# A change to a kernel

A Trainium2 kernel in raw Bass. Each change is traced through the code before it is run; then its result is given, and at the end why.

## The inputs

From the reference program:

~~~python
kernel_name = 'mk_adaln_ffn_d1_seqx_r4_7b7b92'
~~~

The reference program's inputs, by name, type and shape:

~~~text
x: float32 [8, 256, 1024]
itok_B_3_7: int32 [8]
L0_cond_weight: float32 [8, 1024, 1024]
L0_ffn_base_W: float32 [1024, 1024]
L0_ffn_base_b: float32 [1024]
L0_ffn_router_W: float32 [15, 1024]
L0_ffn_router_b: float32 [15]
L0_ffn_A: float32 [8, 16, 1024]
L0_ffn_B: float32 [8, 1024, 16]
L0_ffn_expert_map: int32 [15]
~~~

## The kernel

This version passes the check below.

~~~python
from contextlib import ExitStack
import concourse.bass as bass
from concourse import mybir
F32 = mybir.dt.float32
F32R = mybir.dt.float32r
I32 = mybir.dt.int32
ALU = mybir.AluOpType
ACT = mybir.ActivationFunctionType
AX = mybir.AxisListType
P = 128
W_SLOTS = 4
F32_CHUNKS = 1
LORA_SCALE = 32.0 / 16.0
WARM_UP = 13
MARK = 3.0e38
SBUF_FROM, SBUF_TO = 16512, 229344
B00, B10, B11, T1, T2, T4, T3 = range(7)
S1, S2, S3 = range(3)
def adaln_ffn_kernel(nc, xT, x, ids, wT, a_t, base_t, b_t, router_t, base_b, router_b, expert_map, out):
    NB, _, KC, T = xT.shape
    OC = wT.shape[1]
    D = KC * P
    NT = T // P
    ER = b_t.shape[0]
    NR = expert_map.shape[0]
    E = (NR + 1) // 2
    R = ER // E
    AR = ER + NR + 1
    KH = KC // 2
    NP = 96
    NH = (D - NP) // 2
    PL = AR + NP
    DH = D // 2
    HALF = NP // 2
    N1, PLAIN, N2 = slice(0, NH), slice(NH, NH + NP), slice(NH + NP, D)
    H1, H2 = slice(0, DH), slice(DH, D)
    AT1, AT2 = slice(0, NH), slice(HALF, DH)
    assert 2 * PL <= 512 and DH <= 512 and OC == 2 * KH and NT == 2 and NB >= 4
    ORDER = [o for j in range(KH) for o in (j, j + KH)]
    PLAIN_ORDER = [*range(KH - 1), *range(KH, KC - 1), KH - 1, KC - 1]
    PIECES = 2
    KP = KC // PIECES
    with ExitStack() as ctx:
        def sem(name):
            return ctx.enter_context(nc.semaphore(name))
        spot = [SBUF_FROM]
        def sb(name, shape, dt=F32, over=None):
            size = 4
            for n in shape[1:]:
                size *= n
            offset = spot[0] if over is None else over
            if over is None:
                spot[0] += (size + 31) // 32 * 32
                assert spot[0] <= SBUF_TO, (name, spot[0])
            return nc.alloc_sbuf_tensor_at(name, shape, dt, offset=offset)
        def split_pair(name, shape):
            hi = sb(name + "_hi", shape, F32R)
            at = spot[0]
            lo = sb(name + "_lo", shape, F32R)
            return sb(name + "_raw", shape, F32, over=at), hi, lo
        at_w = spot[0]
        w_raw, w_hi, w_lo = split_pair("w", [P, W_SLOTS, KC, P])
        s_hi = sb("s_hi", [P, 3, KH, P], F32R, over=at_w + 2 * 4 * KC * P)
        s_lo = sb("s_lo", [P, 3, KH, P], F32R, over=at_w + (W_SLOTS + 2) * 4 * KC * P)
        at_x = spot[0]
        x_split = sb("x_split", [P, KC, 2, T], F32R)
        x_raw = sb("x_raw", [P, KC, 2, T], over=at_x)
        at_pl = spot[0]
        pl_split = sb("pl_split", [P, KC, 2, PL], F32R)
        pl_hi, pl_lo = pl_split[:, :, 0, :], pl_split[:, :, 1, :]
        pl_raw = sb("pl_raw", [P, KC, 2, PL], over=at_pl)[:, :, 1, :]
        at_st = spot[0]
        st_raw, st_hi, st_lo = split_pair("st", [P, KH, 7, NH])
        hi_raw = sb("hi_raw", [P, KH, 7, NH], over=at_st)
        at_b = spot[0]
        b_split = sb("b_split", [P, 2, D], F32R)
        b_hi, b_lo = b_split[:, 0, :], b_split[:, 1, :]
        b_raw = sb("b_raw", [P, D], over=at_b + 4 * D)
        a_raw = sb("a_raw", [P, KC, ER], over=at_b)
        y_hi = sb("y_hi", [P, KC, T], F32R)
        at_y = spot[0]
        y_lo = sb("y_lo", [P, KC, T], F32R)
        y_sum = sb("y_sum", [P, KC, T], over=at_y)
        s4_tmp = sb("s4_tmp", [P, KC, T], over=at_y - 4 * KC * T)
        bias = sb("bias", [P, D])
        at_res = spot[0]
        res = sb("res", [P, NT, D])
        x0_raw = sb("x0_raw", [P, KC, T], over=at_res)
        early_raw = [sb(f"early_raw{i}", [P, KC, P], over=at_st + i * 4 * 7 * NH) for i in range(OC - W_SLOTS)]
        at_hwt = spot[0]
        hwt_hi = sb("hwt_hi", [P, NT, P], F32R)
        hwt_lo = sb("hwt_lo", [P, NT, P], F32R)
        hw = sb("hw", [P, NT, ER], over=at_hwt)
        by_expert = sb("by_expert", [P, NT, E, NR], over=at_hwt + 4 * NT * P)
        router_raw = sb("router_raw", [P, KC, NR], over=at_hwt)
        ident = sb("ident", [P, P])
        ids_sb = sb("ids_sb", [1, NB], I32)
        router_bias = sb("router_bias", [P, NR])
        at_maps = spot[0]
        map_i = sb("map_i", [P, NR], I32, over=at_maps)
        map_f = sb("map_f", [P, NR], over=at_maps + 64)
        logits = sb("logits", [P, NT, NR])
        expert_mask = sb("expert_mask", [P, E, NR])
        at_shift = spot[0]
        shift = sb("shift", [P, NT, NR])
        picked = sb("picked", [P, NT, NR], over=at_shift)
        row_max = sb("row_max", [P, NT])
        prob = sb("prob", [P, NT, NR])
        row_sum = sb("row_sum", [P, NT])
        inv_sum = sb("inv_sum", [P, NT])
        top8 = sb("top8", [P, NT, 8])
        marked = sb("marked", [P, NT, NR])
        gate = sb("gate", [P, NT, E])
        gate_n = sb("gate_n", [P, NT, E])
        ar_sum = sb("ar_sum", [P, NT, AR])
        def bank(name, shape):
            return ctx.enter_context(nc.psum_tensor(name, shape, F32))
        y_ps = bank("y_ps", [P, 2, 512])
        pl_ps = bank("pl_ps", [P, NT, 512])
        x_ps = bank("x_ps", [P, 512])
        s_ps = bank("s_ps", [P, 3, 512])
        z_ps, w_ps, v_ps = (s_ps[:, i, :] for i in range(3))
        ids_in = sem("ids_in")
        x0_in = sem("x0_in")
        w0_in = sem("w0_in")
        x_in = [sem(f"x_in{h}") for h in range(2)]
        w_in = [sem(f"w_in{s}") for s in range(W_SLOTS)]
        early_in = [sem(f"early_in{i}") for i in range(OC - W_SLOTS)]
        ar_in = sem("ar_in")
        pl_in = [sem(f"pl_in{h}") for h in range(2)]
        r00_in = sem("r00_in")
        r01_in = sem("r01_in")
        r10_in = sem("r10_in")
        r11_in = sem("r11_in")
        b_in = sem("b_in")
        small_in = sem("small_in")
        bias_in = sem("bias_in")
        res_in = [sem(f"res_in{t}") for t in range(NT)]
        stored = [sem(f"stored{t}") for t in range(NT)]
        stored_first = [sem(f"stored_first{t}") for t in range(NT)]
        x0_hi_done = sem("x0_hi_done")
        x0_lo_done = sem("x0_lo_done")
        x_hi_done = sem("x_hi_done")
        x_lo_done = sem("x_lo_done")
        w_hi_done = sem("w_hi_done")
        w_lo_done = sem("w_lo_done")
        ar_hi_done = sem("ar_hi_done")
        ar_lo_done = sem("ar_lo_done")
        pl_hi_done = sem("pl_hi_done")
        pl_lo_done = sem("pl_lo_done")
        blocks_hi_done = sem("blocks_hi_done")
        blocks_lo_done = sem("blocks_lo_done")
        t1_done = sem("t1_done")
        t2_in = sem("t2_in")
        t3_in = sem("t3_in")
        t4_in = sem("t4_in")
        t1_hi_done = sem("t1_hi_done")
        t2_hi_done = sem("t2_hi_done")
        t3_hi_done = sem("t3_hi_done")
        t4_hi_done = sem("t4_hi_done")
        t_lo_done = sem("t_lo_done")
        b_hi_done = sem("b_hi_done")
        b_lo_done = sem("b_lo_done")
        pad_done = sem("pad_done")
        ident_done = sem("ident_done")
        y_ps_done = sem("y_ps_done")
        y_part_done = sem("y_part_done")
        y_sum_done = sem("y_sum_done")
        y_hi_done = sem("y_hi_done")
        y_lo_done = sem("y_lo_done")
        s1_done = sem("s1_done")
        s_done = sem("s_done")
        s_hi_done = sem("s_hi_done")
        s_lo_done = sem("s_lo_done")
        s4_part_done = sem("s4_part_done")
        s4_done = sem("s4_done")
        s4_hi_done = sem("s4_hi_done")
        s4_lo_done = sem("s4_lo_done")
        ar_done = sem("ar_done")
        ar_part_done = sem("ar_part_done")
        ar_sum_done = sem("ar_sum_done")
        p1_done = sem("p1_done")
        p1_added = sem("p1_added")
        shifted = sem("shifted")
        exp_done = sem("exp_done")
        hw_done = sem("hw_done")
        hwt_done = sem("hwt_done")
        hwt_hi_done = sem("hwt_hi_done")
        hwt_lo_done = sem("hwt_lo_done")
        x_ps_done = sem("x_ps_done")
        z_ps_done = sem("z_ps_done")
        w_ps_done = sem("w_ps_done")
        v_ps_done = sem("v_ps_done")
        x_added = sem("x_added")
        z_added = sem("z_added")
        w_added = sem("w_added")
        v_added = sem("v_added")
        pl_part_added = sem("pl_part_added")
        pl_added = sem("pl_added")
        res_biased = sem("res_biased")
        chain_done = sem("chain_done")
        gate_done = sem("gate_done")
        mask_done = sem("mask_done")
        block = ctx.enter_context(nc.Block())
        def w_uses(b, c):
            if isinstance(b, int) and b == 0:
                return 1
            return (OC // W_SLOTS) * b + c // W_SLOTS - (1 if c % W_SLOTS == 0 else 0)
        def split(b, c):
            return OC * b + c - F32_CHUNKS + 1
        def pair(j):
            return slice(j, j + KH + 1, KH)
        def x_adds(b, i):
            return 4 * b + i - 3
        def z_adds(b, i):
            return 2 * b + i - 1
        @block.sync
        def _(sp):
            sp.dma_start(ids_sb[:, :], ids).then_inc(ids_in, 16)
            def adapter(b):
                return sp.value_load(ids_sb[0:1, bass.ds(b, 1)], min_val=0, max_val=wT.shape[0] - 1)
            def load_w(a, c):
                sp.dma_start(w_raw[:, c % W_SLOTS, :, :],
                             wT[bass.ds(a, 1), ORDER[c]].rearrange("a p k o -> (a p) k o")).then_inc(w_in[c % W_SLOTS], 16)
            def load_x(b, first=False):
                for h in range(2):
                    k = slice(h * KH, (h + 1) * KH)
                    src = xT[b, :, k, :] if first else xT[bass.ds(b, 1), :, k, :].rearrange("b p k t -> (b p) k t")
                    sp.dma_start(x_raw[:, k, 1, :], src).then_inc(x_in[h], 16)
            def load_plain(h):
                k = slice(h * KH, (h + 1) * KH)
                sp.dma_start(pl_raw[:, k, AR:PL], base_t[:, k, PLAIN]).then_inc(pl_in[h], 16)
            def load_block(dst, half, cols, landed):
                sp.dma_start(dst, base_t[:, half * KH:(half + 1) * KH, cols]).then_inc(landed, 16)
            def load_res(b, t, first=False):
                if not first:
                    if isinstance(b, int) and b == 1:
                        sp.wait_ge(stored_first[t], 16)
                    else:
                        sp.wait_ge(stored[t], 16 * (b - 1))
                sp.dma_start(res[:, t, :], x[b, t * P:(t + 1) * P, :] if first else
                             x[bass.ds(b, 1), t * P:(t + 1) * P, :].rearrange("b p d -> (b p) d")).then_inc(res_in[t], 16)
            def store(b, t, cols):
                dst = out[b, t * P:(t + 1) * P, cols] if isinstance(b, int) else \
                    out[bass.ds(b, 1), t * P:(t + 1) * P, cols].rearrange("b p d -> (b p) d")
                sp.dma_start(dst, res[:, t, cols]).then_inc(stored[t], 16)
            def store_element(b, last=False):
                sp.wait_ge(z_added, z_adds(b, 2))
                store(b, 0, slice(0, D))
                if last:
                    sp.wait_ge(v_added, b + 1)
                    store(b, 1, H2)
                sp.wait_ge(x_added, x_adds(b, 4))
                store(b, 1, H1 if last else slice(0, D))
            def stage1_loads(b, this, nxt, last=False):
                for c in range(OC):
                    if c + W_SLOTS < OC or (not last and c < W_SLOTS + 2):
                        sp.wait_ge(y_ps_done, OC * b + c + 1)
                        load_w(this if c + W_SLOTS < OC else nxt, (c + W_SLOTS) % OC)
                    if c in (3, 4):
                        load_res(b, c - 3)
            def stage2_moves(b, nxt):
                sp.wait_ge(y_ps_done, OC * b + OC)
                load_x(b + 1)
                sp.wait_ge(w_ps_done, b + 1)
                for c in (2, 3):
                    load_w(nxt, c)
                store_element(b)
            sp.wait_ge(ids_in, 16)
            id0 = adapter(0)
            sp.dma_start(w_raw[:, 0, :, :], wT[bass.ds(id0, 1), 0].rearrange("a p k o -> (a p) k o")).then_inc(w0_in, 16)
            for c in range(1, W_SLOTS):
                load_w(id0, c)
            for i in range(OC - W_SLOTS):
                sp.dma_start(early_raw[i][:, :, :], wT[bass.ds(id0, 1), ORDER[W_SLOTS + i]].rearrange("a p k o -> (a p) k o")).then_inc(early_in[i], 16)
            sp.dma_start(a_raw[:, :, :], a_t).then_inc(ar_in, 16)
            sp.dma_start(router_raw[:, :, :], router_t).then_inc(ar_in, 16)
            for h in range(2):
                load_plain(h)
            load_block(hi_raw[:, :, T4, :], 0, N1, r00_in)
            load_block(hi_raw[:, :, T3, :], 0, N2, r01_in)
            load_block(st_raw[:, :, T4, :], 1, N1, r10_in)
            load_block(st_raw[:, :, T3, :], 1, N2, r11_in)
            for src, dst in ((expert_map, map_i), (router_b, router_bias)):
                sp.dma_start(dst[:, :], src.rearrange("(a n) -> a n", a=1).to_broadcast([P, src.shape[0]])).then_inc(small_in, 16)
            sp.dma_start(b_raw[:, :], b_t).then_inc(b_in, 16)
            sp.dma_start(bias[:, :], base_b.rearrange("(a n) -> a n", a=1).to_broadcast([P, D])).then_inc(bias_in, 16)
            sp.wait_ge(y_ps_done, F32_CHUNKS)
            sp.wait_ge(x0_lo_done, PIECES)
            for t in range(NT):
                load_res(0, t, first=True)
            id1 = adapter(1)
            for c in range(W_SLOTS):
                sp.wait_ge(y_ps_done, W_SLOTS + c + 1)
                load_w(id1, c)
            load_x(1, first=True)
            id2 = adapter(2)
            stage1_loads(1, id1, id2)
            with sp.Fori(1, NB - 2) as b:
                nxt, after = adapter(b + 1), adapter(b + 2)
                stage2_moves(b, nxt)
                stage1_loads(b + 1, nxt, after)
            final = adapter(NB - 1)
            stage2_moves(NB - 2, final)
            stage1_loads(NB - 1, final, None, last=True)
            store_element(NB - 1, last=True)
            sp.wait_ge(stored[0], 16 * (NB - 1))
            sp.wait_ge(stored[1], 16 * NB)
        @block.scalar
        def _(act):
            def evacuate(b, c):
                act.wait_ge(y_ps_done, OC * b + c + 1)
                nc.scalar.copy(y_sum[:, ORDER[c], :], y_ps[:, c % 2, T:2 * T]).then_inc(y_part_done, 1)
            def make_y_hi(b, j):
                act.wait_ge(y_sum_done, OC * b + 2 * j + 2)
                nc.scalar.copy(y_hi[:, pair(j), :], y_sum[:, pair(j), :]).then_inc(y_hi_done, 1)
            def adapter_hi(b, c):
                act.wait_ge(w_in[c % W_SLOTS], 16 * w_uses(b, c))
                nc.scalar.copy(w_hi[:, c % W_SLOTS, :, :], w_raw[:, c % W_SLOTS, :, :]).then_inc(w_hi_done, 1)
            def early_hi(c):
                act.wait_ge(early_in[c - W_SLOTS], 16)
                if c - W_SLOTS >= F32_CHUNKS:
                    act.wait_ge(y_ps_done, c - W_SLOTS + 1)
                nc.scalar.copy(w_hi[:, c % W_SLOTS, :, :], early_raw[c - W_SLOTS][:, :, :]).then_inc(w_hi_done, 1)
            def sums_hi(b):
                act.wait_ge(s_done, KH * b)
                nc.scalar.copy(s_hi[:, :, :, :], s_ps[:, :, :].rearrange("p s (j t) -> p s j t", t=P)).then_inc(s_hi_done, 1)
            def ar_part(b):
                act.wait_ge(ar_done, 2 * b + 2)
                nc.scalar.copy(ar_sum[:, :, :], pl_ps[:, :, PL:PL + AR]).then_inc(ar_part_done, 1)
            def make_x_hi(b):
                for h in range(2):
                    k = slice(h * KH, (h + 1) * KH)
                    act.wait_ge(x_in[h], 16 * b)
                    nc.scalar.copy(x_split[:, k, 0, :], x_raw[:, k, 1, :]).then_inc(x_hi_done, 1)
            def fourth_hi(b):
                act.wait_ge(s4_done, b)
                nc.scalar.copy(y_hi[:, 0:KH, P:T], y_sum[:, 0:KH, P:T]).then_inc(s4_hi_done, 1)
            def exponential(b):
                act.wait_ge(shifted, b + 1)
                nc.scalar.activation(prob[:, :, :], shift[:, :, :], ACT.Exp).then_inc(exp_done, 1)
            def make_hwt_hi(b):
                act.wait_ge(hwt_done, b + 1)
                nc.scalar.copy(hwt_hi[:, :, :], v_ps[:, 0:T].rearrange("p (t n) -> p t n", n=P)).then_inc(hwt_hi_done, 1)
            def ar_hi():
                act.wait_ge(ar_in, 32)
                nc.scalar.copy(pl_hi[:, :, 0:ER], a_raw[:, :, :]).then_inc(ar_hi_done, 1)
                nc.scalar.copy(pl_hi[:, :, ER:ER + NR], router_raw[:, :, :]).then_inc(ar_hi_done, 1)
            def plain_hi(h):
                k = slice(h * KH, (h + 1) * KH)
                act.wait_ge(pl_in[h], 16)
                nc.scalar.copy(pl_hi[:, k, AR:PL], pl_raw[:, k, AR:PL]).then_inc(pl_hi_done, 1)
            def block_hi(block_of, src):
                nc.scalar.copy(st_hi[:, :, block_of, :], src).then_inc(blocks_hi_done, 1)
            def element(b, last=False):
                for c in range(OC):
                    if not last or c + 2 < OC:
                        adapter_hi(b, c + 2)
                    evacuate(b, c)
                    if c % 2:
                        make_y_hi(b, c // 2)
                    if isinstance(b, int) and b == 1 and c == 6:
                        act.wait_ge(t4_in, 16)
                        nc.scalar.copy(st_hi[:, :, T4, :], st_raw[:, :, T4, :]).then_inc(t4_hi_done, 1)
                sums_hi(b)
                if isinstance(b, int) and b == 1:
                    act.wait_ge(t3_in, 16)
                    nc.scalar.copy(st_hi[:, :, T3, :], st_raw[:, :, T3, :]).then_inc(t3_hi_done, 1)
                ar_part(b)
                exponential(b)
                if not last:
                    make_x_hi(b + 1)
                make_hwt_hi(b)
                fourth_hi(b)
            act.dma_start(x0_raw[:, :, :], xT[0]).then_inc(x0_in, 16)
            for j in range(PIECES):
                k = slice(j * KP, (j + 1) * KP)
                act.wait_ge(x0_in, 16)
                nc.scalar.copy(x_split[:, k, 0, :], x0_raw[:, k, :]).then_inc(x0_hi_done, 1)
            for c in range(F32_CHUNKS, W_SLOTS):
                adapter_hi(0, c)
            for c in range(W_SLOTS, W_SLOTS + F32_CHUNKS):
                early_hi(c)
            for c in range(OC):
                if c >= F32_CHUNKS:
                    evacuate(0, c)
                if c % 2:
                    make_y_hi(0, c // 2)
                if F32_CHUNKS <= c < OC - W_SLOTS:
                    early_hi(c + W_SLOTS)
                if c == 4:
                    ar_hi()
                if c in (5, 6):
                    plain_hi(c - 5)
                if c == 6:
                    act.wait_ge(r00_in, 16)
                    act.wait_ge(w_lo_done, split(0, OC - 1))
                    block_hi(B00, hi_raw[:, :, T4, :])
            act.wait_ge(r10_in, 16)
            block_hi(B10, st_raw[:, :, T4, :])
            ar_part(0)
            act.wait_ge(t1_done, 1)
            nc.scalar.copy(st_hi[:, :, T1, :], st_raw[:, :, T2, :]).then_inc(t1_hi_done, 1)
            act.wait_ge(r11_in, 16)
            block_hi(B11, st_raw[:, :, T3, :])
            exponential(0)
            act.wait_ge(b_in, 16)
            act.wait_ge(ar_lo_done, 2)
            nc.scalar.copy(b_hi[:, :], b_raw[:, :]).then_inc(b_hi_done, 1)
            make_x_hi(1)
            make_hwt_hi(0)
            for c in (OC, OC + 1):
                adapter_hi(0, c)
            act.wait_ge(t2_in, 16)
            nc.scalar.copy(st_hi[:, :, T2, :], st_raw[:, :, T2, :]).then_inc(t2_hi_done, 1)
            element(1)
            with act.Fori(2, NB - 1) as b:
                element(b)
            element(NB - 1, last=True)
        @block.vector
        def _(dve):
            def adapter_lo(b, c):
                s = c % W_SLOTS
                dve.wait_ge(w_hi_done, split(b, c))
                nc.vector.tensor_tensor(w_lo[:, s, :, :], w_raw[:, s, :, :], w_hi[:, s, :, :], ALU.subtract).then_inc(w_lo_done, 1)
            def early_lo(c):
                dve.wait_ge(w_hi_done, split(0, c))
                dve.wait_ge(y_ps_done, c - W_SLOTS + 1)
                nc.vector.tensor_tensor(w_lo[:, c % W_SLOTS, :, :], early_raw[c - W_SLOTS][:, :, :], w_hi[:, c % W_SLOTS, :, :],
                                        ALU.subtract).then_inc(w_lo_done, 1)
            def make_x_lo(b):
                for h in range(2):
                    k = slice(h * KH, (h + 1) * KH)
                    dve.wait_ge(x_hi_done, 2 * (b - 1) + h + 1)
                    nc.vector.tensor_tensor(x_split[:, k, 1, :], x_raw[:, k, 1, :], x_split[:, k, 0, :],
                                            ALU.subtract).then_inc(x_lo_done, 1)
            def make_y_sum(b, c):
                dve.wait_ge(y_part_done, split(b, c))
                o = ORDER[c]
                nc.vector.tensor_tensor(y_sum[:, o, :], y_ps[:, c % 2, 0:T], y_sum[:, o, :], ALU.add).then_inc(y_sum_done, 1)
            def make_y_lo(b, j):
                dve.wait_ge(y_hi_done, KH * b + j + 1)
                nc.vector.tensor_tensor(y_lo[:, pair(j), :], y_sum[:, pair(j), :], y_hi[:, pair(j), :],
                                        ALU.subtract).then_inc(y_lo_done, 1)
            def sums(b, j):
                y00, y10, y11 = y_sum[:, j, 0:P], y_sum[:, j, P:T], y_sum[:, j + KH, P:T]
                s1, s2, s3 = (s_ps[:, i, j * P:(j + 1) * P] for i in (S1, S2, S3))
                dve.wait_ge(y_sum_done, OC * b + 2 * j + 2)
                nc.vector.tensor_tensor(s1, y10, y11, ALU.subtract).then_inc(s1_done, 1)
                nc.vector.tensor_tensor(s3, y00, y10, ALU.subtract)
                dve.wait_ge(s1_done, KH * (b - 1) + j + 1)
                nc.vector.tensor_tensor(s2, s1, y00, ALU.subtract).then_inc(s_done, 1)
            def sums_lo(b):
                dve.wait_ge(s_hi_done, b)
                nc.vector.tensor_tensor(s_lo[:, :, :, :], s_ps[:, :, :].rearrange("p s (j t) -> p s j t", t=P), s_hi[:, :, :, :],
                                        ALU.subtract).then_inc(s_lo_done, 1)
            def fourth(b):
                dve.wait_ge(ar_done, 2 * b + 1)
                dve.wait_ge(s_lo_done, b)
                nc.vector.tensor_tensor(y_sum[:, 0:KH, P:T], y_hi[:, KH:KC, 0:P], s_hi[:, S2, :, :], ALU.add).then_inc(s4_part_done, 1)
                nc.vector.tensor_tensor(s4_tmp[:, 0:KH, P:T], y_lo[:, KH:KC, 0:P], s_lo[:, S2, :, :], ALU.add).then_inc(s4_part_done, 1)
                dve.wait_ge(s4_part_done, 2 * b)
                nc.vector.tensor_tensor(y_sum[:, 0:KH, P:T], y_sum[:, 0:KH, P:T], s4_tmp[:, 0:KH, P:T], ALU.add).then_inc(s4_done, 1)
            def fourth_lo(b):
                dve.wait_ge(s4_hi_done, b)
                nc.vector.tensor_tensor(y_lo[:, 0:KH, P:T], y_sum[:, 0:KH, P:T], y_hi[:, 0:KH, P:T], ALU.subtract).then_inc(s4_lo_done, 1)
            def per_tile(ap, n):
                return ap.rearrange("p (t n) -> p t n", t=1).to_broadcast([P, NT, n])
            def routing_logits(b):
                at = 11 * b
                if isinstance(b, int) and b == 0:
                    dve.wait_ge(mask_done, 1 + E)
                    dve.wait_ge(small_in, 32)
                dve.wait_ge(ar_part_done, b + 1)
                nc.vector.tensor_tensor(ar_sum[:, :, :], pl_ps[:, :, 0:AR], ar_sum[:, :, :], ALU.add).then_inc(ar_sum_done, 1)
                dve.wait_ge(ar_sum_done, b + 1)
                nc.vector.tensor_tensor(logits[:, :, :], ar_sum[:, :, ER:ER + NR], per_tile(router_bias[:, :], NR),
                                        ALU.add).then_inc(chain_done, 1)
                dve.wait_ge(chain_done, at + 1)
                nc.vector.tensor_reduce(row_max[:, :], logits[:, :, :], AX.X, ALU.max).then_inc(chain_done, 1)
                for t in range(NT):
                    nc.vector.max(top8[:, t, :], logits[:, t, :]).then_inc(chain_done, 1)
                dve.wait_ge(chain_done, at + 4)
                nc.vector.tensor_tensor(shift[:, :, :], logits[:, :, :],
                                        row_max[:, :].rearrange("p (t n) -> p t n", n=1).to_broadcast([P, NT, NR]),
                                        ALU.subtract).then_inc(shifted, 1)
                for t in range(NT):
                    nc.vector.match_replace(marked[:, t, :], top8[:, t, :], logits[:, t, :], MARK).then_inc(chain_done, 1)
            def routing_gates(b):
                at = 11 * b
                dve.wait_ge(exp_done, b + 1)
                nc.vector.tensor_reduce(row_sum[:, :], prob[:, :, :], AX.X, ALU.add).then_inc(chain_done, 1)
                dve.wait_ge(chain_done, at + 6)
                for t in range(NT):
                    nc.vector.scalar_tensor_tensor(out=picked[:, t, :], in0=marked[:, t, :], scalar=row_max[:, t:t + 1],
                                                   in1=prob[:, t, :], op0=ALU.is_gt, op1=ALU.mult).then_inc(chain_done, 1)
                dve.wait_ge(chain_done, at + 9)
                nc.vector.tensor_tensor(by_expert[:, :, :, :],
                                        picked[:, :, :].rearrange("p t (e n) -> p t e n", e=1).to_broadcast([P, NT, E, NR]),
                                        expert_mask[:, :, :].rearrange("p (t e) n -> p t e n", t=1).to_broadcast([P, NT, E, NR]),
                                        ALU.mult).then_inc(chain_done, 1)
                nc.vector.reciprocal(inv_sum[:, :], row_sum[:, :]).then_inc(chain_done, 1)
                dve.wait_ge(chain_done, at + 10)
                nc.vector.tensor_reduce(gate[:, :, :], by_expert[:, :, :, :], AX.X, ALU.add).then_inc(gate_done, 1)
                dve.wait_ge(gate_done, 2 * b + 1)
                dve.wait_ge(chain_done, at + 11)
                nc.vector.scalar_tensor_tensor(out=gate_n[:, :, :], in0=gate[:, :, :], scalar=LORA_SCALE,
                                               in1=inv_sum[:, :].rearrange("p (t n) -> p t n", n=1).to_broadcast([P, NT, E]),
                                               op0=ALU.mult, op1=ALU.mult).then_inc(gate_done, 1)
                dve.wait_ge(gate_done, 2 * b + 2)
                nc.vector.tensor_tensor(hw[:, :, :].rearrange("p t (e r) -> p t e r", e=E),
                                        ar_sum[:, :, 0:ER].rearrange("p t (e r) -> p t e r", e=E),
                                        gate_n[:, :, :].rearrange("p t (e r) -> p t e r", r=1).to_broadcast([P, NT, E, R]),
                                        ALU.mult).then_inc(hw_done, 1)
            def make_hwt_lo(b):
                dve.wait_ge(hwt_hi_done, b + 1)
                nc.vector.tensor_tensor(hwt_lo[:, :, :], v_ps[:, 0:T].rearrange("p (t n) -> p t n", n=P), hwt_hi[:, :, :],
                                        ALU.subtract).then_inc(hwt_lo_done, 1)
            def add_bias(b, t):
                dve.wait_ge(res_in[t], 16 * (b + 1))
                nc.vector.tensor_tensor(res[:, t, :], res[:, t, :], bias[:, :], ALU.add).then_inc(res_biased, 1)
            def add(t, cols, ps):
                return nc.vector.tensor_tensor(res[:, t, cols], ps, res[:, t, cols], ALU.add)
            def take(t, cols, ps):
                return nc.vector.tensor_tensor(res[:, t, cols], res[:, t, cols], ps, ALU.subtract)
            def add_plain(b):
                dve.wait_ge(ar_done, 2 * b + 2)
                nc.vector.tensor_tensor(res[:, :, PLAIN], pl_ps[:, :, AR:PL], res[:, :, PLAIN], ALU.add).then_inc(pl_part_added, 1)
                dve.wait_ge(pl_part_added, b + 1)
                nc.vector.tensor_tensor(res[:, :, PLAIN], pl_ps[:, :, PL + AR:2 * PL], res[:, :, PLAIN], ALU.add).then_inc(pl_added, 1)
            def stage2(b, last):
                second = isinstance(b, int) and b == 1
                dve.wait_ge(res_biased, 2 * b + 2)
                dve.wait_ge(x_ps_done, x_adds(b, 1))
                add(0, N1, x_ps[:, AT1]).then_inc(x_added, 1)
                routing_gates(b)
                dve.wait_ge(z_ps_done, z_adds(b, 1))
                add(1, N2, z_ps[:, AT2]).then_inc(z_added, 1)
                if second:
                    t3_lo()
                else:
                    fourth(b)
                dve.wait_ge(x_ps_done, x_adds(b, 2))
                take(0, N2, x_ps[:, AT1]).then_inc(x_added, 1)
                make_hwt_lo(b)
                if second:
                    fourth(b)
                fourth_lo(b)
                if not last and not second:
                    make_x_lo(b + 1)
                dve.wait_ge(x_ps_done, x_adds(b, 3))
                dve.wait_ge(z_added, z_adds(b, 1))
                take(1, N2, x_ps[:, AT1]).then_inc(x_added, 1)
                if second:
                    t4_lo()
                    make_x_lo(b + 1)
                add_plain(b)
                dve.wait_ge(pl_added, b + 1)
                dve.wait_ge(w_ps_done, b + 1)
                dve.wait_ge(x_added, x_adds(b, 1))
                add(0, H1, w_ps[:, 0:DH]).then_inc(w_added, 1)
                dve.wait_ge(z_ps_done, z_adds(b, 2))
                dve.wait_ge(x_added, x_adds(b, 2))
                add(0, H2, z_ps[:, 0:DH]).then_inc(z_added, 1)
                dve.wait_ge(v_ps_done, b + 1)
                dve.wait_ge(x_added, x_adds(b, 3))
                add(1, H2, v_ps[:, 0:DH]).then_inc(v_added, 1)
                dve.wait_ge(x_ps_done, x_adds(b, 4))
                add(1, H1, x_ps[:, 0:DH]).then_inc(x_added, 1)
            def ar_lo():
                dve.wait_ge(ar_hi_done, 2)
                nc.vector.tensor_tensor(pl_lo[:, :, 0:ER], a_raw[:, :, :], pl_hi[:, :, 0:ER], ALU.subtract).then_inc(ar_lo_done, 1)
                nc.vector.tensor_tensor(pl_lo[:, :, ER:ER + NR], router_raw[:, :, :], pl_hi[:, :, ER:ER + NR],
                                        ALU.subtract).then_inc(ar_lo_done, 1)
            def plain_lo(h):
                k = slice(h * KH, (h + 1) * KH)
                dve.wait_ge(pl_hi_done, h + 1)
                nc.vector.tensor_tensor(pl_lo[:, k, AR:PL], pl_raw[:, k, AR:PL], pl_hi[:, k, AR:PL], ALU.subtract).then_inc(pl_lo_done, 1)
            def block_lo(n, block_of, src):
                dve.wait_ge(blocks_hi_done, n)
                nc.vector.tensor_tensor(st_lo[:, :, block_of, :], src, st_hi[:, :, block_of, :], ALU.subtract).then_inc(blocks_lo_done, 1)
            r00, r01 = hi_raw[:, :, T4, :], hi_raw[:, :, T3, :]
            r10, r11 = st_raw[:, :, T4, :], st_raw[:, :, T3, :]
            r_t1 = st_raw[:, :, T2, :]
            def block_sum_1():
                dve.wait_ge(r00_in, 16)
                dve.wait_ge(r01_in, 16)
                nc.vector.tensor_tensor(r_t1, r01, r00, ALU.add).then_inc(t1_done, 1)
            def t1_lo():
                dve.wait_ge(t1_hi_done, 1)
                nc.vector.tensor_tensor(st_lo[:, :, T1, :], r_t1, st_hi[:, :, T1, :], ALU.subtract).then_inc(t_lo_done, 1)
            def t2_lo():
                dve.wait_ge(t2_hi_done, 1)
                dve.wait_ge(t4_in, 16)
                nc.vector.tensor_tensor(st_lo[:, :, T2, :], st_raw[:, :, T2, :], st_hi[:, :, T2, :], ALU.subtract).then_inc(t_lo_done, 1)
            def t3_lo():
                dve.wait_ge(t3_hi_done, 1)
                nc.vector.tensor_tensor(st_lo[:, :, T3, :], st_raw[:, :, T3, :], st_hi[:, :, T3, :], ALU.subtract).then_inc(t_lo_done, 1)
            def t4_lo():
                dve.wait_ge(t4_hi_done, 1)
                nc.vector.tensor_tensor(st_lo[:, :, T4, :], st_raw[:, :, T4, :], st_hi[:, :, T4, :], ALU.subtract).then_inc(t_lo_done, 1)
            def element(b, last=False):
                second = isinstance(b, int) and b == 1
                dve.wait_ge(z_added, z_adds(b, 0))
                dve.wait_ge(w_added, b)
                dve.wait_ge(v_added, b)
                for c in range(OC):
                    if not last or c + 2 < OC:
                        adapter_lo(b, c + 2)
                    make_y_sum(b, c)
                    if c % 2:
                        sums(b, c // 2)
                        dve.wait_ge(s_done, KH * (b - 1) + c // 2 + 1)
                        make_y_lo(b, c // 2)
                    if second and c == 0:
                        t2_lo()
                    if c == 6:
                        add_bias(b, 0)
                add_bias(b, 1)
                sums_lo(b)
                routing_logits(b)
                stage2(b, last)
            for j in range(PIECES):
                k = slice(j * KP, (j + 1) * KP)
                dve.wait_ge(x0_hi_done, j + 1)
                nc.vector.tensor_tensor(x_split[:, k, 1, :], x0_raw[:, k, :], x_split[:, k, 0, :], ALU.subtract).then_inc(x0_lo_done, 1)
            for c in range(F32_CHUNKS, W_SLOTS):
                adapter_lo(0, c)
            for c in range(OC):
                if c < F32_CHUNKS:
                    dve.wait_ge(y_ps_done, c + 1)
                    nc.vector.tensor_copy(y_sum[:, ORDER[c], :], y_ps[:, c, 0:T]).then_inc(y_sum_done, 1)
                else:
                    make_y_sum(0, c)
                if c % 2:
                    make_y_lo(0, c // 2)
                if c < OC - W_SLOTS:
                    early_lo(c + W_SLOTS)
                if c == 4:
                    ar_lo()
                if c in (5, 6):
                    plain_lo(c - 5)
            block_lo(1, B00, r00)
            block_sum_1()
            block_lo(2, B10, r10)
            dve.wait_ge(res_in[0], 16)
            dve.wait_ge(p1_done, 1)
            take(0, N2, w_ps[:, AT1]).then_inc(p1_added, 1)
            routing_logits(0)
            dve.wait_ge(res_in[1], 16)
            dve.wait_ge(p1_done, 2)
            take(1, N2, x_ps[:, AT1]).then_inc(p1_added, 1)
            t1_lo()
            routing_gates(0)
            block_lo(3, B11, r11)
            dve.wait_ge(b_hi_done, 1)
            nc.vector.tensor_tensor(b_lo[:, :], b_raw[:, :], b_hi[:, :], ALU.subtract).then_inc(b_lo_done, 1)
            dve.wait_ge(bias_in, 16)
            dve.wait_ge(p1_added, 2)
            add_bias(0, 0)
            make_hwt_lo(0)
            add_bias(0, 1)
            make_x_lo(1)
            for c in (OC, OC + 1):
                adapter_lo(0, c)
            dve.wait_ge(res_biased, 2)
            add_plain(0)
            dve.wait_ge(pl_added, 1)
            dve.wait_ge(w_ps_done, 1)
            add(0, H1, w_ps[:, 0:DH]).then_inc(w_added, 1)
            dve.wait_ge(z_ps_done, 1)
            add(0, H2, z_ps[:, 0:DH]).then_inc(z_added, 1)
            dve.wait_ge(x_ps_done, 1)
            add(1, H1, x_ps[:, 0:DH]).then_inc(x_added, 1)
            dve.wait_ge(v_ps_done, 1)
            add(1, H2, v_ps[:, 0:DH]).then_inc(v_added, 1)
            element(1)
            with dve.Fori(2, NB - 1) as b:
                element(b)
            element(NB - 1, last=True)
        @block.tensor
        def _(pe):
            def stage1_chunk(b, c):
                s = c % W_SLOTS
                pe.wait_ge(w_lo_done, split(b, c))
                pe.wait_ge(y_sum_done, OC * b + c - 1)
                for k in range(KC):
                    nc.tensor.matmul(y_ps[:, c % 2, :], w_hi[:, s, k, :], x_split[:, k, :, :].rearrange("p s t -> p (s t)"),
                                     start=(k == 0), stop=False)
                    mm = nc.tensor.matmul(y_ps[:, c % 2, 0:T], w_lo[:, s, k, :], x_split[:, k, 0, :], start=False, stop=(k == KC - 1))
                mm.then_inc(y_ps_done, 1)
            def stage1_float32(c):
                if c > 0:
                    pe.wait_ge(w_in[c], 16)
                for k in range(KC):
                    if c == 0 and k == 0:
                        pe.wait_ge(w0_in, 16)
                    if c == 0 and k == 0:
                        pe.wait_ge(x0_in, 16)
                    mm = nc.tensor.matmul(y_ps[:, c, 0:T], w_raw[:, c, k, :], x0_raw[:, k, :], start=(k == 0), stop=(k == KC - 1))
                mm.then_inc(y_ps_done, 1)
            def plain(b, first=False):
                for t, part in ((1, 0), (0, 0), (1, 1), (0, 1)):
                    for k in PLAIN_ORDER[:KC - 2] if part == 0 else PLAIN_ORDER[KC - 2:]:
                        if first and t == 1 and k in (0, KH):
                            pe.wait_ge(pl_lo_done, k // KH + 1)
                        if t == 1 and k < KH:
                            pe.wait_ge(y_lo_done, KH * b + k + 1)
                        hi, lo = (y[:, k, t * P:(t + 1) * P] for y in (y_hi, y_lo))
                        nc.tensor.matmul(pl_ps[:, t, 0:2 * PL], hi, pl_split[:, k, :, :].rearrange("p s n -> p (s n)"), start=(k == 0), stop=False)
                        mm = nc.tensor.matmul(pl_ps[:, t, 0:PL], lo, pl_split[:, k, 0, :], start=False, stop=(k == KC - 1))
                    if part:
                        mm.then_inc(ar_done, 1)
            def product(ps, y_block, block_of, begins=True, at=AT1):
                dst = ps[:, at]
                hi, lo = y_block
                for j in range(KH):
                    nc.tensor.matmul(dst, hi(j), st_hi[:, j, block_of, :], start=begins and j == 0, stop=False, skip_group_check=not begins)
                    nc.tensor.matmul(dst, hi(j), st_lo[:, j, block_of, :], start=False, stop=False, skip_group_check=not begins)
                    mm = nc.tensor.matmul(dst, lo(j), st_hi[:, j, block_of, :], start=False, stop=(j == KH - 1),
                                          skip_group_check=not begins)
                return mm
            def y_block(half, t):
                return [(lambda j, y=y: y[:, half * KH + j, t * P:(t + 1) * P]) for y in (y_hi, y_lo)]
            def s_block(i):
                return [(lambda j, s=s: s[:, i, j, :]) for s in (s_hi, s_lo)]
            def lora_b(t, ps, cols, begins=False):
                dst = ps[:, 0:DH]
                skip = not begins
                nc.tensor.matmul(dst, hwt_hi[:, t, :], b_hi[:, cols], start=begins, stop=False, skip_group_check=skip)
                nc.tensor.matmul(dst, hwt_hi[:, t, :], b_lo[:, cols], start=False, stop=False, skip_group_check=skip)
                return nc.tensor.matmul(dst, hwt_lo[:, t, :], b_hi[:, cols], start=False, stop=True, skip_group_check=skip)
            def transposes():
                for t in range(NT):
                    mm = nc.tensor.matmul(v_ps[:, t * P:(t + 1) * P], hw[:, t, :], ident[:, :], is_transpose=True,
                                          start=(t == 0), stop=True, skip_group_check=True)
                mm.then_inc(hwt_done, 1)
            def first_stage2():
                pe.wait_ge(pad_done, 2)
                pe.wait_ge(ar_lo_done, 2)
                plain(0, first=True)
                pe.wait_ge(blocks_lo_done, 1)
                product(w_ps, y_block(0, 0), B00).then_inc(p1_done, 1)
                product(x_ps, y_block(0, 1), B00).then_inc(p1_done, 1)
                pe.wait_ge(blocks_lo_done, 2)
                pe.wait_ge(p1_added, 1)
                product(w_ps, y_block(1, 0), B10, begins=False)
                pe.wait_ge(p1_added, 2)
                product(x_ps, y_block(1, 1), B10, begins=False)
                pe.wait_ge(t_lo_done, 1)
                product(z_ps, y_block(0, 0), T1, at=AT2)
                pe.wait_ge(hw_done, 1)
                transposes()
                pe.wait_ge(blocks_lo_done, 3)
                product(z_ps, y_block(1, 0), B11, begins=False, at=AT2)
                pe.wait_ge(b_lo_done, 1)
                pe.wait_ge(hwt_lo_done, 1)
                lora_b(0, w_ps, H1).then_inc(w_ps_done, 1)
                lora_b(0, z_ps, H2).then_inc(z_ps_done, 1)
                lora_b(1, x_ps, H1).then_inc(x_ps_done, 1)
                product(v_ps, y_block(0, 1), T1, at=AT2)
                product(v_ps, y_block(1, 1), B11, begins=False, at=AT2)
                lora_b(1, v_ps, H2).then_inc(v_ps_done, 1)
            def stage2(b):
                pe.wait_ge(pl_added, b)
                plain(b)
                pe.wait_ge(x_added, x_adds(b, 0))
                product(x_ps, y_block(0, 0), B00).then_inc(x_ps_done, 1)
                pe.wait_ge(s_lo_done, b)
                pe.wait_ge(z_added, z_adds(b, 0))
                product(z_ps, s_block(S1), T1, at=AT2).then_inc(z_ps_done, 1)
                pe.wait_ge(t_lo_done, 2)
                pe.wait_ge(x_added, x_adds(b, 1))
                product(x_ps, s_block(S2), T2, begins=False).then_inc(x_ps_done, 1)
                pe.wait_ge(hw_done, b + 1)
                pe.wait_ge(v_added, b)
                transposes()
                pe.wait_ge(w_added, b)
                product(w_ps, y_block(1, 0), B10)
                pe.wait_ge(t_lo_done, 3)
                pe.wait_ge(x_added, x_adds(b, 2))
                product(x_ps, s_block(S3), T3, begins=False).then_inc(x_ps_done, 1)
                pe.wait_ge(z_added, z_adds(b, 1))
                pe.wait_ge(s4_lo_done, b)
                product(z_ps, y_block(0, 1), B11, begins=False, at=AT2)
                pe.wait_ge(hwt_lo_done, b + 1)
                lora_b(0, w_ps, H1).then_inc(w_ps_done, 1)
                lora_b(0, z_ps, H2).then_inc(z_ps_done, 1)
                lora_b(1, v_ps, H2, begins=True).then_inc(v_ps_done, 1)
                pe.wait_ge(t_lo_done, 4)
                pe.wait_ge(x_added, x_adds(b, 3))
                product(x_ps, y_block(1, 1), T4, begins=False)
                lora_b(1, x_ps, H1).then_inc(x_ps_done, 1)
            def element(b):
                pe.wait_ge(x_lo_done, 2 * b)
                for c in range(OC):
                    stage1_chunk(b, c)
                stage2(b)
            pe.wait_ge(ident_done, 2)
            for i in range(WARM_UP):
                nc.tensor.matmul(v_ps[:, 0:P], ident[:, :], ident[:, :], start=True, stop=True)
            for c in range(F32_CHUNKS):
                stage1_float32(c)
            pe.wait_ge(x0_lo_done, PIECES)
            for c in range(F32_CHUNKS, OC):
                stage1_chunk(0, c)
            first_stage2()
            with pe.Fori(1, NB - 1) as b:
                element(b)
            element(NB - 1)
        @block.gpsimd
        def _(pool):
            nc.gpsimd.memset(ident[:, :], 0.0).then_inc(ident_done, 1)
            pool.wait_ge(ident_done, 1)
            nc.gpsimd.affine_select(out=ident[:, :], in_=ident[:, :], compare_op=ALU.not_equal, fill=1.0, base=0,
                                    pattern=[[-1, P]], channel_multiplier=1).then_inc(ident_done, 1)
            nc.gpsimd.memset(pl_hi[:, :, AR - 1:AR].bitcast(F32), 0.0).then_inc(pad_done, 1)
            nc.gpsimd.memset(pl_lo[:, :, AR - 1:AR].bitcast(F32), 0.0).then_inc(pad_done, 1)
            def add_block(dst, src, landed):
                pool.dma_start(dst, src, accum_op=ALU.add).then_inc(landed, 16)
            pool.wait_ge(small_in, 32)
            nc.gpsimd.tensor_copy(map_f[:, :], map_i[:, :]).then_inc(mask_done, 1)
            pool.wait_ge(mask_done, 1)
            for e in range(E):
                nc.gpsimd.tensor_scalar(expert_mask[:, e, :], map_f[:, :], float(e), None, ALU.is_equal).then_inc(mask_done, 1)
            pool.wait_ge(t_lo_done, 1)
            add_block(st_raw[:, :, T2, :], base_t[:, KH:KC, N2], t2_in)
            pool.wait_ge(blocks_lo_done, 3)
            add_block(st_raw[:, :, T3, :], base_t[:, 0:KH, N2], t3_in)
            pool.wait_ge(t2_in, 16)
            add_block(st_raw[:, :, T4, :], st_raw[:, :, T2, :], t4_in)
            pool.wait_ge(z_added, 1)
            pool.dma_start(out[0, 0:P, :], res[:, 0, :]).then_inc(stored_first[0], 16)
            pool.wait_ge(v_added, 1)
            pool.dma_start(out[0, P:T, :], res[:, 1, :]).then_inc(stored_first[1], 16)
def kernel(x, itok_B_3_7, L0_cond_weight, L0_ffn_base_W, L0_ffn_base_b, L0_ffn_router_W, L0_ffn_router_b,
           L0_ffn_A, L0_ffn_B, L0_ffn_expert_map):
    import numpy as np
    import concourse.bacc as bacc
    from concourse.bass_utils import run_bass_kernel_spmd
    nc = bacc.Bacc("TRN2", target_bir_lowering=False, num_devices=1)
    NB, T, D = x.shape
    NA = L0_cond_weight.shape[0]
    E, R, _ = L0_ffn_A.shape
    NR = L0_ffn_router_W.shape[0]
    KC = D // P
    x, cond, base, a, bm, router = (np.asarray(v) for v in (x, L0_cond_weight, L0_ffn_base_W, L0_ffn_A, L0_ffn_B, L0_ffn_router_W))
    arrays = {
        "xT": x.reshape(NB, T, KC, P).transpose(0, 3, 2, 1),
        "x": x,
        "ids": np.asarray(itok_B_3_7).reshape(1, NB),
        "wT": cond.reshape(NA, KC, P, KC, P).transpose(0, 1, 4, 3, 2),
        "a_t": a.reshape(E * R, KC, P).transpose(2, 1, 0),
        "base_t": base.reshape(D, KC, P).transpose(2, 1, 0),
        "b_t": bm.transpose(0, 2, 1).reshape(E * R, D),
        "router_t": router.reshape(NR, KC, P).transpose(2, 1, 0),
        "base_b": np.asarray(L0_ffn_base_b),
        "router_b": np.asarray(L0_ffn_router_b),
        "expert_map": np.asarray(L0_ffn_expert_map),
    }
    arrays = {name: np.ascontiguousarray(v) for name, v in arrays.items()}
    args = [nc.dram_tensor(f"in_{name}", v.shape, mybir.dt.from_np(v.dtype), kind="ExternalInput").ap() for name, v in arrays.items()]
    args.append(nc.dram_tensor("out", (NB, T, D), F32, kind="ExternalOutput").ap())
    adaln_ffn_kernel(nc, *args)
    result = run_bass_kernel_spmd(nc, [{f"in_{name}": v for name, v in arrays.items()}], core_ids=[0])
    return result.results[0]["out"]
~~~

## The check

Each version is built for the chip and then run in the instruction-level simulator with its race detector on. The run must end, and the outputs must be finite and agree with the reference within bounds. A version can fail by a data race, a semaphore race, a deadlock, NaN or inf, wrong values, a read of memory that it has not written, or a refusal by the build. The simulator fills memory that was never written with NaN and refuses most reads of bytes that still belong to an earlier tile. The race detector takes semaphore waits and drains, with what follows from them, as order. Queue order serves between TensorE's matmuls and transposes, except in the row-tile case below; on another engine it does not order a compute instruction's write after an earlier compute instruction's read, whatever the distance. It also counts as data races, when nothing orders them, two engines on one PSUM bank and 32-partition quadrant, reads included; two matmuls from different row tiles of one tiling mode into one bank and quadrant; and two Pool instructions in which different Q7 cores both read or both write the same 16 partitions, the cores being counted from each operand's start partition. A wait on an engine's compute instruction covers its earlier compute instructions. Most reads of SBUF or PSUM bytes last written under another tensor's name are refused, padding included.

## Change 1, to the kernel above

~~~diff
--- before.py
+++ after.py
@@ -34,6 +34,7 @@
     HALF = NP // 2
     N1, PLAIN, N2 = slice(0, NH), slice(NH, NH + NP), slice(NH + NP, D)
     H1, H2 = slice(0, DH), slice(DH, D)
+    LAST = slice(0, DH // 2), slice(DH // 2, DH)
     AT1, AT2 = slice(0, NH), slice(HALF, DH)
     assert 2 * PL <= 512 and DH <= 512 and OC == 2 * KH and NT == 2 and NB >= 4
     ORDER = [o for j in range(KH) for o in (j, j + KH)]
@@ -250,8 +251,12 @@
                 if last:
                     sp.wait_ge(v_added, b + 1)
                     store(b, 1, H2)
-                sp.wait_ge(x_added, x_adds(b, 4))
-                store(b, 1, H1 if last else slice(0, D))
+                    for i, cols in enumerate(LAST):
+                        sp.wait_ge(x_added, x_adds(b, 4 + i))
+                        store(b, 1, cols)
+                else:
+                    sp.wait_ge(x_added, x_adds(b, 4))
+                    store(b, 1, slice(0, D))
             def stage1_loads(b, this, nxt, last=False):
                 for c in range(OC):
                     if c + W_SLOTS < OC or (not last and c < W_SLOTS + 2):
@@ -565,8 +570,9 @@
                 dve.wait_ge(v_ps_done, b + 1)
                 dve.wait_ge(x_added, x_adds(b, 3))
                 add(1, H2, v_ps[:, 0:DH]).then_inc(v_added, 1)
-                dve.wait_ge(x_ps_done, x_adds(b, 4))
-                add(1, H1, x_ps[:, 0:DH]).then_inc(x_added, 1)
+                for i, cols in enumerate(LAST if last else (H1,)):
+                    dve.wait_ge(x_ps_done, x_adds(b, 4 + i))
+                    add(1, cols, x_ps[:, cols]).then_inc(x_added, 1)
             def ar_lo():
                 dve.wait_ge(ar_hi_done, 2)
                 nc.vector.tensor_tensor(pl_lo[:, :, 0:ER], a_raw[:, :, :], pl_hi[:, :, 0:ER], ALU.subtract).then_inc(ar_lo_done, 1)
@@ -724,8 +730,8 @@
                 return [(lambda j, y=y: y[:, half * KH + j, t * P:(t + 1) * P]) for y in (y_hi, y_lo)]
             def s_block(i):
                 return [(lambda j, s=s: s[:, i, j, :]) for s in (s_hi, s_lo)]
-            def lora_b(t, ps, cols, begins=False):
-                dst = ps[:, 0:DH]
+            def lora_b(t, ps, cols, begins=False, at=slice(0, DH)):
+                dst = ps[:, at]
                 skip = not begins
                 nc.tensor.matmul(dst, hwt_hi[:, t, :], b_hi[:, cols], start=begins, stop=False, skip_group_check=skip)
                 nc.tensor.matmul(dst, hwt_hi[:, t, :], b_lo[:, cols], start=False, stop=False, skip_group_check=skip)
@@ -761,7 +767,7 @@
                 product(v_ps, y_block(0, 1), T1, at=AT2)
                 product(v_ps, y_block(1, 1), B11, begins=False, at=AT2)
                 lora_b(1, v_ps, H2).then_inc(v_ps_done, 1)
-            def stage2(b):
+            def stage2(b, last=False):
                 pe.wait_ge(pl_added, b)
                 plain(b)
                 pe.wait_ge(x_added, x_adds(b, 0))
@@ -790,12 +796,13 @@
                 pe.wait_ge(t_lo_done, 4)
                 pe.wait_ge(x_added, x_adds(b, 3))
                 product(x_ps, y_block(1, 1), T4, begins=False)
-                lora_b(1, x_ps, H1).then_inc(x_ps_done, 1)
-            def element(b):
+                for cols in LAST if last else (H1,):
+                    lora_b(1, x_ps, cols, at=cols).then_inc(x_ps_done, 1)
+            def element(b, last=False):
                 pe.wait_ge(x_lo_done, 2 * b)
                 for c in range(OC):
                     stage1_chunk(b, c)
-                stage2(b)
+                stage2(b, last)
             pe.wait_ge(ident_done, 2)
             for i in range(WARM_UP):
                 nc.tensor.matmul(v_ps[:, 0:P], ident[:, :], ident[:, :], start=True, stop=True)
@@ -807,7 +814,7 @@
             first_stage2()
             with pe.Fori(1, NB - 1) as b:
                 element(b)
-            element(NB - 1)
+            element(NB - 1, last=True)
         @block.gpsimd
         def _(pool):
             nc.gpsimd.memset(ident[:, :], 0.0).then_inc(ident_done, 1)
~~~

### Trace

1. The hunks, in order.
 - `LAST = slice(0, DH // 2), slice(DH // 2, DH)`: two column halves of `H1`.
 - `store_element`: for the last element, the tile-1 `H1` store becomes two stores. These wait for `x_added` at `x_adds(b, 4)` and `x_adds(b, 5)`, and both increment `stored[1]`.
 - Vector `stage2`: for the last element, the final add on `x_ps` becomes two, each with its own wait on `x_ps_done` and its own increment of `x_added`.
 - `lora_b`: gains `at`, default `slice(0, DH)`.
 - Tensor `stage2(b, last=False)` and `element(b, last=False)`: the final `lora_b(1, x_ps, H1)` becomes two calls, one per half, each incrementing `x_ps_done`.
 - The tail calls `element(NB - 1, last=True)` on the tensor engine.
 - The final waits of sync, `sp.wait_ge(stored[0], 16 * (NB - 1))` and `sp.wait_ge(stored[1], 16 * NB)`, are untouched.

2. Operands and shapes. In the last element the calls are `lora_b(1, x_ps, cols, at=cols)`. `dst` is `x_ps[:, 0:DH//2]`, then `x_ps[:, DH//2:DH]`. The moving operand is `b_hi[:, cols]` or `b_lo[:, cols]` with the same width. `DH <= 512` is asserted, so each output lies in one bank, and the two outputs lie in the same one, because `x_ps = bank("x_ps", [P, 512])` is 2 KiB per partition. The residual columns `res[:, 1, cols]` match, since `H1` starts at 0. `lora_b` for other callers keeps `at=slice(0, DH)`; for non-last elements `cols` is `H1`, so `at=H1` equals the old slice. Shapes are legal.

3. Accumulation. Both new calls have `begins=False`, so all six matmuls use `start=False`. No `has_written` bit is cleared between them. The columns were written by the S1-type products: `product(x_ps, y_block(0, 0), B00)` with start over `AT1` = `0:NH`. Then `add` and the other products follow without start. Columns `NH:DH` carry a clear bit after the start, so the first lora matmul overwrites there and the next ones add. Splitting at `DH//2` changes no column's sequence: each column still gets hi*hi, hi*lo, lo*hi in that order. Values agree.

4. Counting `x_ps_done`. `x_adds(b, i)` is `4b + i - 3`. Element 0 gives 1 increment = `x_adds(0, 4)`. Element 1 gives 2, 3, 4, 5. A middle element b ends at `4b + 1`. For NB = 4 the last is b = 3: three products reach 10, 11, 12, and the two lora calls reach 13 and 14. Vector waits for `x_adds(3, 4)` = 13 and `x_adds(3, 5)` = 14. Both can be met. `x_added` likewise goes to 13 after the first half and 14 after the second; sync waits for 13 and 14. No deadlock here.

5. What orders vector's first half-read against the tensor engine's second half-write? The tensor lines are:
 `for cols in LAST if last else (H1,):`
 `lora_b(1, x_ps, cols, at=cols).then_inc(x_ps_done, 1)`
 Nothing is waited on between the two calls. The second call's three matmuls write `x_ps[:, DH//2:DH]` right after the first group's increment to 13. The vector side is:
 `dve.wait_ge(x_ps_done, x_adds(b, 4 + i))`
 `add(1, cols, x_ps[:, cols])`
 With i = 0 it is released at 13 and reads `x_ps[:, 0:DH//2]`. That read is ordered after the first group and earlier, but no edge joins it to the second group. The matmuls wait for no `x_added` after `x_adds(b, 3)` = 12, and vector's first wait does not cover 14.

6. Are those two accesses in conflict, given disjoint columns? `x_ps` is a single bank. The stationary `hwt_hi[:, t, :]` has 128 columns, so the output covers all four quadrants; the vector read covers all 128 partitions too. The Trainium skill's PSUM page states that any two different engines on one bank and 32-partition quadrant at once raise `PSUM_COLLISION`, disjoint columns included, and that guarding must be by bank and quadrant rather than by address. The check counts the same thing as a data race. The conflict stands whatever the durations are, because it depends on missing order and not on measured overlap.

7. Does the rest of the kernel avoid this pattern, so that the new one is really new? Within a middle element every `product(x_ps, ...)` is preceded by a wait on `x_added` for the previous add: `x_adds(b, 0)`, then `x_adds(b, 1)`, `x_adds(b, 2)`, `x_adds(b, 3)`. The old final `lora_b` was followed on this bank only by the next element's `pe.wait_ge(x_added, x_adds(b, 0))`. So before the change each read of `x_ps` closed before the next write into it. The last element's second half lacks that closing.

8. Neighbouring vector ordering. The second add's `res[:, 1, DH//2:DH]` follows `add_plain` and `take(1, N2, ...)`. The write to `PLAIN` columns is covered by `dve.wait_ge(pl_added, b + 1)`, and the bias by `res_biased`. The two new adds touch disjoint columns of `res` and only read `x_ps`, so nothing is wanted between them. The first half-store reads columns `0:DH//2` of `res` while vector writes `DH//2:DH`; bytes are disjoint. The sync waits on `x_added` cover each half. These close.

9. Stores at the end. On `stored[1]`, elements 1 to NB-2 give NB-2 stores. The last element now gives H2, first half, second half: NB+1 stores in total, 16*(NB+1) increments. The final wait is still `sp.wait_ge(stored[1], 16 * NB)`. For NB = 4 it passes at 64 of 80. The DMA page warns that DMAs in flight sharing a semaphore can fill each other's count, so this wait can be met by different mixes of the three stores, and the last store need not have landed. This is a second fault of the semaphore kind, but it lies at the very end, after the adds of step 5.

10. Weighing. The unordered access of step 5 is structural and holds on every schedule: tensor writes and vector reads on the `x_ps` bank in the last element. It is met before the last half-store can be issued, because that store waits for `x_added` = 14. The stale final count of step 9 comes later and would appear as a semaphore race. The forecast is a data race, in the form of a PSUM bank conflict between the second `lora_b` and the first half add.

Verdict before the run: it fails with a data race (chance of passing: 3 in 100).

### Result

The version failed with a data race.

~~~text
PsumBankConflict: PSUM bank conflict (core 0): DVE READ(x_ps) and the earlier PE WRITE(x_ps) both use PSUM bank 4, partitions 0-31, and nothing orders them: the earlier instruction is PE instruction #2084 and engine DVE is only synchronized with PE instructions through #2081.
Prior Instruction I-2331 :  PE Matmult out=[dt.float32@x_ps_set+256:[[512, 128], [1, 256]]] in=[dt.float32r@b_split_62_set+256:[[2048, 128], [1, 256]], dt.float32r@hwt_lo_77_set+128:[[256, 128], [1, 128]]] start_tensor_calc=False stop_tensor_calc=True tile_size=(128, 128) tile_position=(0, 0)  update:S[x_ps_done]++1
Current Instruction I-1377 : DVE TensorTensor wait:S[x_ps_done]>=29 out=[dt.float32@res_70_set+1024:[[2048, 128], [1, 256]]] in=[dt.float32@x_ps_set:[[512, 128], [1, 256]], dt.float32@res_70_set+1024:[[2048, 128], [1, 256]]] op=AluOpType.add  update:S[x_added]++1
~~~

## Trying a fix

Steps 5 and 6 found this: PE #2084 ends the second `lora_b`, while DVE's `x_ps_done>=29` reaches only #2081. The second call must wait for the first half's `x_added`, keeping both halves split. Step 9's short `stored[1]` count needs `NB + 1`.

~~~diff
--- before.py
+++ after.py
@@ -311,5 +311,5 @@
             store_element(NB - 1, last=True)
             sp.wait_ge(stored[0], 16 * (NB - 1))
-            sp.wait_ge(stored[1], 16 * NB)
+            sp.wait_ge(stored[1], 16 * (NB + 1))
         @block.scalar
         def _(act):
@@ -797,5 +797,7 @@
                 pe.wait_ge(x_added, x_adds(b, 3))
                 product(x_ps, y_block(1, 1), T4, begins=False)
-                for cols in LAST if last else (H1,):
+                for i, cols in enumerate(LAST if last else (H1,)):
+                    if i:
+                        pe.wait_ge(x_added, x_adds(b, 3 + i))
                     lora_b(1, x_ps, cols, at=cols).then_inc(x_ps_done, 1)
             def element(b, last=False):
~~~

The second group now starts only after the first half's read, and the second read already waits for that group. Vector needs just the first group to reach `x_adds(b, 4)`, so the new wait forms no cycle. The final count covers `NB - 2` earlier stores and three last ones. The remaining risk is a miscount, which would deadlock; the recount leaves it small. Chance of passing: 94 in 100.

The patched version passed the check.

The run confirms the bank order on `x_ps`; it was not run on a chip. The `stored[1]` hunk was not tested alone. The patch cures the fault and gives up the overlap of the second `lora_b` with the first half's add. "The second call must wait" is too strong: Vector could instead wait for `x_adds(b, 5)` before its first half. "A miscount, which would deadlock" holds only for a count too high.

## Why change 1 failed

The rule that decides the case is the one in the Trainium skill's PSUM page: guard by bank and quadrant, not by address. Before the change, one `lora_b` closed the bank's last group, Vector's single read followed its increment, and the next write waited for `x_added`.

A chip is exposed too: that page measured that TensorE writes overlapping VectorE reads raise the collision error, mostly with wrong data for the reader. Whether these two overlap in time there is not run.

The trace in hindsight. Step 5 decided it, with step 6 supplying the bank rule. The results confirm both.

Step 3 is false where it says "S1-type products: `product(x_ps, y_block(0, 0), B00)`". That product takes a y block with B00, and the S1 product goes to `z_ps`. The accumulation argument is unaffected.

Step 9's second fault is real by the code, but no run showed it: the first run stopped at the bank conflict. With b = 7 as the last element, NB is 8, `stored[1]` receives 9 stores = 144, and the failing version waits for 128. The patched version waits for all 144, and it passed with both hunks in place.

To carry over. When a final PSUM result is split so that one half is read while matmuls still produce the other, check that the later matmuls write another bank or other quadrants, that they wait for the read, or that the read waits for them, since disjoint columns of one bank do not separate the engines. Also recount the final store wait when stores are added.
